# A change to a kernel

A Trainium2 kernel in raw Bass. Each change is traced through the code before it is run; then its result is given, and at the end why.

## The inputs

From the reference program:

~~~python
kernel_name = 'mk_seq_postln_d1_jaxref_r4_b59cee'
_drawn_inputs = setup_inputs
def setup_inputs(seed: int=0):
    np.random.seed(seed)
    _w = jnp.asarray
    def _L0_attn_setup():
        import jax, jax.numpy as jnp
        import numpy as np
        IN_FEATURES = 512
        HEAD_NUM = 64
        D = IN_FEATURES // HEAD_NUM
        SCALE = float(np.sqrt(D))
        key = jax.random.key(seed)
        ks = jax.random.split(key, 9)
        F = IN_FEATURES
        x = jax.random.normal(ks[0], (4, 256, F), dtype=jnp.float32)
        w = lambda k: jax.random.normal(k, (F, F), dtype=jnp.float32) * 0.02
        b = lambda k: jax.random.normal(k, (F,), dtype=jnp.float32) * 0.01
        return {'x': x, 'Wq': w(ks[1]), 'bq': b(ks[2]), 'Wk': w(ks[3]), 'bk': b(ks[4]), 'Wv': w(ks[5]), 'bv': b(ks[6]), 'Wo': w(ks[7]), 'bo': b(ks[8])}
    _L0_attn_in = _L0_attn_setup()
    def _L0_ffn_setup():
        import jax, jax.numpy as jnp
        import numpy as np
        TOPK = 6
        CAP = 256
        ROUTE_SCALE = 1.0
        key = jax.random.key(seed)
        k = jax.random.split(key, 6)
        B, T, C = (2, 512, 512)
        E, H, HS = (64, 64, 128)
        std = 0.01
        return {'x': jax.random.normal(k[0], (B, T, C), jnp.float32), 'w_gate': jax.random.normal(k[1], (C, E), jnp.float32) * std, 'w_shared_up': jax.random.normal(k[2], (C, 2 * HS), jnp.float32) * std, 'w_shared_down': jax.random.normal(k[3], (HS, C), jnp.float32) * std, 'w_up': jax.random.normal(k[4], (E, C, 2 * H), jnp.float32) * std, 'w_down': jax.random.normal(k[5], (E, H, C), jnp.float32) * std}
    _L0_ffn_in = _L0_ffn_setup()
    _d = {'L0_attn_x': _L0_attn_in['x'], 'L0_attn_Wq': _L0_attn_in['Wq'], 'L0_attn_bq': _L0_attn_in['bq'], 'L0_attn_Wk': _L0_attn_in['Wk'], 'L0_attn_bk': _L0_attn_in['bk'], 'L0_attn_Wv': _L0_attn_in['Wv'], 'L0_attn_bv': _L0_attn_in['bv'], 'L0_attn_Wo': _L0_attn_in['Wo'], 'L0_attn_bo': _L0_attn_in['bo'], 'L0_ffn_w_gate': _L0_ffn_in['w_gate'], 'L0_ffn_w_shared_up': _L0_ffn_in['w_shared_up'], 'L0_ffn_w_shared_down': _L0_ffn_in['w_shared_down'], 'L0_ffn_w_up': _L0_ffn_in['w_up'], 'L0_ffn_w_down': _L0_ffn_in['w_down']}
    _x0 = _d['L0_attn_x']
    _d['L0_attn_x'] = jax.random.normal(jax.random.fold_in(jax.random.key(seed), 1), (1, 2048, 512), dtype=_x0.dtype)
    del _x0
    return _d
def setup_inputs(seed=0):
    import zlib
    import numpy as np
    out = dict(_drawn_inputs(seed))
    spreads = {}
    factors = {'L0_attn_Wq': 8.0,
     'L0_attn_bq': 8.0,
     'L0_attn_Wk': 8.0,
     'L0_attn_bk': 8.0,
     'L0_attn_Wv': 7.693,
     'L0_attn_bv': 8.0,
     'L0_attn_Wo': 6.288,
     'L0_attn_bo': 5.907,
     'L0_ffn_w_gate': 8.0,
     'L0_ffn_w_shared_up': 8.0,
     'L0_ffn_w_shared_down': 8.0,
     'L0_ffn_w_up': 8.0,
     'L0_ffn_w_down': 8.0}
    for name, (base, spread) in spreads.items():
        noise = np.random.default_rng([zlib.crc32(name.encode()), seed]).standard_normal(out[name].shape)
        drawn = base * np.exp(spread * noise) if base else spread * noise
        out[name] = jnp.asarray(drawn.astype(out[name].dtype))
    for name, factor in factors.items():
        out[name] = (out[name] * factor).astype(out[name].dtype)
    return out
~~~

## The kernel

This version passes the check below. Parts that the changes do not touch are left out, as marked.

~~~python
from contextlib import ExitStack
import numpy as np
import concourse.bass as bass
from concourse import mybir
F32 = mybir.dt.float32
F32R = mybir.dt.float32r
BF16 = mybir.dt.bfloat16
U32 = mybir.dt.uint32
ALU = mybir.AluOpType
ACT = mybir.ActivationFunctionType
AX = mybir.AxisListType
P = 128
BANK = 512
class Counter:
    def __init__(self, handle):
        self.handle, self.count = handle, 0
    def add(self, n):
        self.count += n
        return (self, self.count)
class Queue:
    def __init__(self):
        self.ops, self.seen = [], {}
    def wait(self, *marks):
        for mark in marks:
            if mark is None:
                continue
            counter, value = mark
            if self.seen.get(id(counter), 0) < value:
                self.seen[id(counter)] = value
                self.ops.append(lambda e, h=counter.handle, v=value: e.wait_ge(h, v))
    def do(self, op, counter=None, by=1):
        if counter is None:
            self.ops.append(op)
            return None
        self.ops.append(lambda e, h=counter.handle: op(e).then_inc(h, by))
        return counter.add(by)
    def run(self, e):
        for op in self.ops:
            op(e)
def build(nc, x, Wq, bq, Wk, bk, Wv, bv, Wo, bo, w_gate, w_sup, w_sdown, w_up, w_down, out):
    _, T, C = x.shape
    D = 64
    H = C // D
    SCALE = float(np.sqrt(8.0))
    E = w_gate.shape[1]
    HE = w_down.shape[1]
    HS = w_sdown.shape[0]
    TOPK, CAP, EPS = 6, 256, 1e-5
    KC = C // P
    NT = T // P
    QC = 256
    QT = QC // P
    NCH = T // QC
    HALF = T // 2
    KT4 = T // P // 4
    SKIP = 1 << 17
    ctx = ExitStack()
    with ctx:
        def sb(name, shape, dt=F32, stack=ctx):
            return stack.enter_context(nc.sbuf_tensor(name, shape, dt))
        def counter(name):
            return Counter(ctx.enter_context(nc.semaphore(name)))
        def hbm(name, shape, dt=F32):
            return nc.dram_tensor(name, shape, dt).ap()
        q_hbm = hbm("q_hbm", (H // 2, 2, P, T))
        x1_hbm = hbm("x1_hbm", (T, C))
        disp_hbm = hbm("disp_hbm", (E * CAP, C))
        y_hbm = hbm("y_hbm", (E * CAP, C))
        slots = [ctx.enter_context(nc.psum_tensor(f"slot{i}", [P, 2 * BANK], F32)) for i in range(3)]
        pv_acc = ctx.enter_context(nc.psum_tensor("pv_acc", [P, BANK], F32))
        misc = ctx.enter_context(nc.psum_tensor("misc", [P, BANK], F32))
        slot_free = [[], [], []]
        slot_turn = [0]
        def take_slot():
            i = slot_turn[0] % 3
            slot_turn[0] += 1
            return i, slots[i]
        ident = sb("ident", [P, P])
        slot_of = sb("slot_of", [P, NT, TOPK], U32)
        weight_of = sb("weight_of", [P, NT, TOPK])
        half_neg = sb("half_neg", [P, 1])
        att = ExitStack()
        rows_first = ExitStack()
        stage = [sb(f"stage{i}", [P, 2, C], F32, rows_first) for i in range(NT // 2)]
        rows_first.close()
        k_stack = sb("k_stack", [P, H, T], F32R, att)
        early = ExitStack()
        raw_k = ExitStack()
# ... lines 89 to 92 left out
        w_raw += [sb(f"w_raw{i}", [P, KC, C], F32, early) for i in (1, 2)]
        q_hi.append(sb("q_hi1", [P, 2 * BANK], F32R, early))
        q_lo.append(sb("q_lo1", [P, 2 * BANK], F32R, early))
        x_lo = sb("x_lo", [P, NT, KC, P], F32R, early)
        early.close()
        v_pair = sb("v_pair", [P, NT, H, P], F32R, att)
        wo_sb = sb("wo_sb", [P, KC, C], F32, att)
        wg_sb = sb("wg_sb", [P, KC, E], F32, att)
        bo_all = sb("bo_all", [P, C], F32, att)
        before = sb("before", [P, P], BF16, att)
        ones_bf = sb("ones_bf", [P, P], BF16, att)
        iota_e = sb("iota_e", [P, E], F32, att)
        count_so_far = sb("count_so_far", [P, E], BF16, att)
        pro = ExitStack()
        x_hi = sb("x_hi", [P, NT, KC, P], F32R, pro)
        w_hi, w_lo = [None] * 2, [None] * 2
        w_hi[0], w_lo[0] = (sb(name, [P, KC, C], F32R, pro) for name in ("w_hi0", "w_lo0"))
        v_rows = ExitStack()
        bv_all = sb("bv_all", [P, C], F32, v_rows)
        v_gap = sb("v_gap", [P, C], F32, v_rows)
        v_plain = [sb(f"v_plain{i}", [P, 2, C], F32, v_rows) for i in range(2)]
        v_rows.close()
        w_hi[1], w_lo[1] = (sb(name, [P, KC, C], F32R, pro) for name in ("w_hi1", "w_lo1"))
        zeros = sb("zeros", [P, C // 2], F32, pro)
        bias_k = sb("bias_k", [P, KC], F32, pro)
        bias_q = sb("bias_q", [P, KC], F32, pro)
        pro.close()
        prob = sb("prob", [P, 2, QT, T], F32, att)
        p_hi = [sb(f"p_hi{i}", [P, 4, QC], F32R, att) for i in range(2)]
        p_lo = [sb(f"p_lo{i}", [P, 4, QC], F32R, att) for i in range(2)]
        q_stack = [sb(f"q_stack{i}", [P, 2, QC], F32R, att) for i in range(2)]
        row_min = sb("row_min", [P, 2, QT, 2], F32, att)
        row_sum = sb("row_sum", [P, 2, QT, 2], F32, att)
        row_inv = sb("row_inv", [P, QT], F32, att)
        scaled = sb("scaled", [P, QC], F32, att)
        moved = sb("moved", [P, QC], F32, att)
        feats = sb("feats", [P, H // 2, QC], F32, att)
        resid = [sb(f"resid{i}", [P, C], F32, att) for i in range(QT)]
        x1 = sb("x1", [P, C], F32, att)
        x1_t = sb("x1_t", [P, KC, P], F32, att)
        small = sb("small", [P, 20], F32, att)
        stats, top_sum, top_f = small[:, 0:6], small[:, 6:7], small[:, 7:13]
        mean_var, rstd = (small[:, 13:15], small[:, 15:17]), (small[:, 17:18], small[:, 18:19])
        score = sb("score", [P, E], F32, att)
        top = sb("top", [P, 8], F32, att)
        top_i = sb("top_i", [P, 8], U32, att)
        onehot = x1_t[:, 0:TOPK * E // P, :].rearrange("p a b -> p (a b)").rearrange("p (k e) -> p k e", e=E)
        picked = sb("picked", [P, E], BF16, att)
        place, over, slot_f = (x1_t[:, KC - 1, 8 * i:8 * i + TOPK] for i in range(3))
        scat = sb("scat", [P, TOPK], U32, att)
        att.close()
        NB, NY = 5, 3
        rows = [sb(f"rows{i}", [P, 2, C]) for i in range(NB)]
        up_w = [sb(f"up_w{i}", [P, KC, 2 * HE]) for i in range(NB)]
        down_w = [sb(f"down_w{i}", [HE, C]) for i in range(NB)]
        sup_w = sb("sup_w", [P, KC, 2 * HS])
        sdown_w = sb("sdown_w", [HS, C])
        rows_t = [sb(f"rows_t{i}", [P, KC, CAP]) for i in range(2)]
        gate_e = [sb(f"gate_e{i}", [P, CAP]) for i in range(2)]
        gate_g = [sb(f"gate_g{i}", [P, CAP]) for i in range(2)]
        hid = [sb(f"hid{i}", [P, CAP]) for i in range(2)]
        y_out = [sb(f"y_out{i}", [P, 2, C]) for i in range(NY)]
        base = sb("base", [P, NT, C])
        NG, NF = 24, 4
        got = [sb(f"got{i}", [P, C]) for i in range(NG)]
        f_stats = sb("f_stats", [P, 2, 6])
        f_mv = sb("f_mv", [P, NT, 2])
        f_rstd = sb("f_rstd", [P, NT])
        final = [sb(f"final{i}", [P, C]) for i in range(NF)]
        pe, act, dve, pool, sp = Queue(), Queue(), Queue(), Queue(), Queue()
        c_pe = {n: counter(f"pe_{n}") for n in ("fill", "scores", "turned", "pv", "misc")}
        c_act = {n: counter(f"act_{n}") for n in ("hi", "exp", "misc")}
        c_dve = {n: counter(f"dve_{n}") for n in ("min", "lo", "chain")}
        c_pool = {n: counter(f"pool_{n}") for n in ("const", "chain", "lo")}
        d = {n: counter(f"dma_{n}") for n in (
            "wk", "wq", "wv", "bias", "bv", "once", "zero", "qst0", "qst1", "moved", "feats", "resid0", "resid1", "sup", "x0", "x1", "x2", "x3", "x4", "x5", "x6", "x7",
            "q0", "q1", "st", "r0", "r1", "r2", "r3", "r4", "y0", "y1", "y2", "o0", "o1", "o2", "o3")}
        d_got = [counter(f"dma_got{i}") for i in range(NG)]
        def chain(op):
            dve.wait((c_dve["chain"], c_dve["chain"].count))
            return dve.do(op, c_dve["chain"])
        def pool_chain(op):
            pool.wait((c_pool["chain"], c_pool["chain"].count))
            return pool.do(op, c_pool["chain"])
        def bank_product(dst, pairs, start=True, stop=True):
            for n, (a, b) in enumerate(pairs[:-1]):
                pe.do(lambda e, a=a, b=b, n=n: e.matmul(dst, a, b, start=start and n == 0, stop=False))
            a, b = pairs[-1]
            return lambda e: e.matmul(dst, a, b, start=start and len(pairs) == 1, stop=stop)
# ... lines 182 to 196 left out
        def w_view(w):
            return w.rearrange("(k p) n -> p k n", p=P)
        x_rows = x.rearrange("b (g t p) n -> (b g) p t n", t=2, p=P)
        def load_x(groups):
            return [sp.do(lambda e, g=g: e.dma_start(stage[g][:, :, :], x_rows[g]), d[f"x{g}"], 16) for g in groups]
# ... lines 202 to 207 left out
        wv_in = sp.do(lambda e: e.dma_start(w_raw[2][:, :, :], w_view(Wv)), d["wv"], 16)
        def split_weights(i, landed, *free):
            act.wait(landed, *free)
            rounded = act.do(lambda e: e.activation(w_hi[i % 2][:, :, :], w_raw[i][:, :, :], ACT.Copy), c_act["hi"])
            dve.wait(rounded)
            return dve.do(lambda e: e.tensor_tensor(
                w_lo[i % 2][:, :, :], w_raw[i][:, :, :], w_hi[i % 2][:, :, :].bitcast(F32), ALU.subtract), c_dve["lo"])
        w_split = []
        for g in range(NT // 2):
# ... lines 217 to 231 left out
            x_split = dve.do(lambda e, view=view, tiles=tiles: e.tensor_tensor(
                x_lo[:, tiles, :, :], view, x_hi[:, tiles, :, :].bitcast(F32), ALU.subtract), c_dve["lo"])
            slot_free[i] = [x_split]
            if g == 4:
                w_split.append(split_weights(0, wk_in))
        sp.wait(zeros_ready)
        zero_row = zeros[:, :].unsqueeze(1).to_broadcast([P, 4, C // 2])
        disp_pieces = disp_hbm.rearrange("(g p t) (u n) -> g p (t u) n", p=P, t=2, u=2)
        zero_pieces = [lambda e, g=g: e.dma_start(disp_pieces[g], zero_row) for g in range(E * CAP // (P * 2))]
        def zero_some(count):
            for _ in range(count):
                if zero_pieces:
                    sp.do(zero_pieces.pop(0), d["zero"], 16)
        q_stored = [None] * 2
        def three_products(a, b):
            return [(a[0], b[0]), (a[0], b[1]), (a[1], b[0])]
        for n_w, (name, bias) in enumerate((("k", bias_k), ("q", bias_q))):
            for pair in range(H // 2):
                for g in range(T // (2 * BANK)):
# ... lines 251 to 260 left out
                    if name == "k":
                        zero_some(4)
                        for odd in range(2):
# ... lines 264 to 268 left out
                            slot_free[i] = [dve.do(lambda e, h=h, hi=hi, lo=lo, slot=slot, tok=tok, bias=bias, pair=pair:
                                                  e.scalar_tensor_tensor(
                                out=k_stack[lo, h, tok], in0=slot[hi, :], scalar=bias[hi, pair:pair + 1],
                                in1=k_stack[hi, h, tok].bitcast(F32), op0=ALU.add, op1=ALU.subtract), c_dve["lo"])]
                    else:
                        zero_some(2)
# ... lines 275 to 279 left out
                        slot_free[i] = [dve.do(lambda e, slot=slot, bias=bias, pair=pair, qh=qh, ql=ql: e.scalar_tensor_tensor(
                            out=ql[:, :], in0=slot[:, :], scalar=bias[:, pair:pair + 1],
                            in1=qh[:, :].bitcast(F32), op0=ALU.add, op1=ALU.subtract), c_dve["lo"])]
                        sp.wait(*slot_free[i])
                        for part, src in ((0, qh), (1, ql)):
                            q_stored[g % 2] = sp.do(lambda e, src=src, part=part, pair=pair, tok=tok: e.dma_start(
                                q_hbm[pair, part, :, tok], src[:, :].bitcast(F32)), d[f"qst{g % 2}"], 16)
                if (name, pair) == ("k", 0):
                    w_split.append(split_weights(1, wq_in))
            if name == "k":
                w_split.append(split_weights(2, wv_in, made))
                for a, b in ((wo_sb[:, :, :], w_view(Wo)), (wg_sb[:, :, :], w_view(w_gate)),
                             (bo_all[:, :], bo.partition_broadcast(P))):
# ... lines 293 to 296 left out
        for g in range(NT // 2):
# ... lines 298 to 317 left out
            for t in range(2):
                src = vp[:, t, :].rearrange("p (h c) -> p h c", h=H)
                op = (lambda e, g=g, t=t, src=src: e.tensor_tensor(
                    v_pair[:, 2 * g + t, :, D:P], src, v_pair[:, 2 * g + t, :, 0:D].bitcast(F32), ALU.subtract))
                v_split[g % 2].append(dve.do(op, c_dve["lo"]) if t else pool_chain(op))
        def phase_end():
            marks = [(c, c.count) for c in (*c_pe.values(), *c_act.values(), *c_dve.values(), *c_pool.values(),
                                            *d.values()) if c.count]
            for q in (pe, act, dve, pool, sp):
                q.wait(*marks)
        groups = [(c, h) for c in range(NCH) for h in range(H)]
        q_in, q_read = {}, [None] * 2
        lowest, exp_done, t_read, hi_done, lo_done, pv_read = {}, {}, {}, {}, {}, [None] * 2
        copy_read = {}
        misc_free = [None]
        pv_free = [None]
        def load_q(m):
            c, h = groups[m]
            sp.wait(q_read[m % 2])
            src = q_hbm[h // 2, :, (h % 2) * D:(h % 2 + 1) * D, c * QC:(c + 1) * QC].rearrange("s c q -> c s q")
            for half in (slice(0, D), slice(D, P)):
                q_in[m] = sp.do(lambda e, half=half: e.dma_start(q_stack[m % 2][half, :, :].bitcast(F32), src),
                                d[f"q{m % 2}"], 16)
        def scores(m, u):
            c, h = groups[m]
            half, j = divmod(u, QT)
            i, slot = take_slot()
            pe.wait(q_in[m])
# ... lines 346 to 359 left out
        def keep_scores(m, u, i, slot, made):
            half, j = divmod(u, QT)
            dve.wait(made, t_read.get((m - 2, half)), copy_read.get((m - 2, half)))
            first = 3.0e38 if half == 0 else row_min[:, m % 2, j, 0:1]
            if half:
                dve.wait((c_dve["min"], c_dve["min"].count))
            low = dve.do(lambda e: e.tensor_scalar(
                prob[:, m % 2, j, half * HALF:(half + 1) * HALF], slot[:, :], -1.0 / SCALE, first, ALU.mult, ALU.min,
                accum_out=row_min[:, m % 2, j, half:half + 1]), c_dve["min"])
            slot_free[i] = [low]
            lowest[m, j] = low
        def raise_exp(m, u):
            half, j = divmod(u, QT)
            act.wait(lowest[m, j])
            exp_done[m, j, half] = act.do(lambda e: e.activation(
                prob[:, m % 2, j, half * HALF:(half + 1) * HALF], prob[:, m % 2, j, half * HALF:(half + 1) * HALF],
                ACT.Exp, bias=row_min[:, m % 2, j, 1:2], scale=-1.0,
                accum_out=row_sum[:, m % 2, j, half:half + 1]), c_act["exp"])
        def turn(m, u):
            i, slot = take_slot()
            view = slot[:, :].rearrange("p (t q) -> p t q", t=4)
            pe.wait(*slot_free[i], *(exp_done[m, j, u // 2] for j in range(QT)))
            b = u % 2
            for t in range(4):
                for j in range(QT):
                    op = (lambda e, t=t, j=j: e.transpose(
                        view[:, t, j * P:(j + 1) * P], prob[:, m % 2, j, (4 * u + t) * P:(4 * u + t + 1) * P],
                        ident[:, :]))
                    if (t % 2, j) == (1, QT - 1):
                        made = pe.do(op, c_pe["turned"])
                    else:
# ... lines 391 to 396 left out
            if u % 2:
# ... lines 398 to 401 left out
                lo_done[b, 1] = copy_read[m, u // 2] = pool.do(lambda e, two=two: e.tensor_tensor(
                    p_lo[b][:, two, :], copy, p_hi[b][:, two, :].bitcast(F32), ALU.subtract), c_pool["lo"])
            t_read[m, u // 2] = made
            return i, view
        def split_lo(u, i, view):
            b = u % 2
            for half in range(2 - u % 2):
                dve.wait(hi_done[b, half])
                two = slice(2 * half, 2 * half + 2)
                lo_done[b, half] = dve.do(lambda e, two=two: e.tensor_tensor(
                    p_lo[b][:, two, :], view[:, two, :], p_hi[b][:, two, :].bitcast(F32), ALU.subtract), c_dve["lo"])
            slot_free[i] = [lo_done[b, 0], slot_free[i][0] if u % 2 else lo_done[b, 1]]
        def times_v(m, u):
# ... lines 415 to 429 left out
        inv_done = {}
        inverted = {}
        def invert_sums(m):
            dve.wait(*(exp_done[m, j, 1] for j in range(QT)))
            chain(lambda e: e.tensor_tensor(row_inv[:, :], row_sum[:, m % 2, :, 0], row_sum[:, m % 2, :, 1], ALU.add))
            inverted[m] = chain(lambda e: e.reciprocal(row_inv[:, :], row_inv[:, :]))
        def spread_inverse(m):
            pe.wait(inverted[m], misc_free[0])
            for j in range(QT):
                made = pe.do(lambda e, j=j: e.transpose(
                    misc[:, j * P:(j + 1) * P], row_inv[:, j:j + 1].to_broadcast([P, P]), ident[:, :]), c_pe["misc"])
            act.wait(made, feats_done.get(m - 1))
            inv_done[m] = act.do(lambda e: e.activation(scaled[:, :], misc[:, 0:QC], ACT.Copy), c_act["misc"])
            misc_free[0] = inv_done[m]
        feats_read, feats_done, moved_done = [None], {}, [None]
        def finish_group(m):
            dve.wait(inv_done[m], pv_read[1], moved_done[0])
            pv_free[0] = done = dve.do(lambda e: e.tensor_tensor(
                scaled[:, :], pv_acc[:, 0:QC], scaled[:, :], ALU.mult), c_dve["chain"])
            sp.wait(done)
            return done, sp.do(lambda e: e.dma_start(moved[0:D, :], scaled[D:P, :]), d["moved"], 16)
        def join_halves(m, done, lo_in):
            pair, odd = divmod(groups[m][1], 2)
            target = moved[0:D, :] if odd else feats[0:D, pair, :]
            pool.wait(done, lo_in, feats_read[0])
            moved_done[0] = feats_done[m] = pool_chain(lambda e: e.tensor_tensor(
                target, scaled[0:D, :], moved[0:D, :], ALU.add))
            if odd:
                sp.wait(feats_done[m])
                moved_done[0] = feats_done[m] = sp.do(lambda e: e.dma_start(
                    feats[D:P, pair, :], target), d["feats"], 16)
        x_tiles = x.rearrange("b (t p) n -> (b t) p n", p=P)
        x1_stored, scattered, counted = [None], [None], [None]
        scat_counters = [counter("dma_scat")]
        resid_free = [None] * QT
        resid_in, biased = {}, {}
        def load_resid(c):
            for j in range(QT):
                sp.wait(resid_free[j])
                resid_in[j] = sp.do(lambda e, j=j: e.dma_start(resid[j][:, :], x_tiles[c * QT + j]), d[f"resid{j}"], 16)
        def bias_resid(j):
            pool.wait(resid_in[j])
            biased[j] = pool_chain(lambda e: e.tensor_tensor(resid[j][:, :], resid[j][:, :], bo_all[:, :], ALU.add))
        def chunk_end(c):
            def steps(count):
                yield from [None] * (2 * count)
            def project(j):
                pe.wait(feats_done[c * H + H - 1], feats_done[c * H + H - 2], misc_free[0])
                made = pe.do(bank_product(misc[:, :], [
                    (feats[:, k, j * P:(j + 1) * P], wo_sb[:, k, :]) for k in range(KC)]), c_pe["misc"])
                feats_read[0] = made
                return made
            def add_resid(j, made):
                dve.wait(made, biased[j])
                misc_free[0] = chain(lambda e: e.tensor_tensor(resid[j][:, :], misc[:, :], resid[j][:, :], ALU.add))
            def measure(j):
                chain(lambda e: e.bn_stats(stats[:, :], resid[j][:, :]))
                chain(lambda e: e.bn_aggr(mean_var[j][:, :], stats[:, :]))
                return chain(lambda e: e.tensor_scalar(mean_var[j][:, 1:2], mean_var[j][:, 1:2], EPS, None, ALU.add))
            def root(j, var):
                pool.wait(var)
                return pool_chain(lambda e: e.tensor_tensor(rstd[j][:, :], mean_var[j][:, 1:2], half_neg[:, :], ALU.pow))
            def dispatch(t, j, rooted):
                dve.wait(rooted, scattered[0], x1_stored[0])
                normed = resid_free[j] = chain(lambda e: e.tensor_scalar(
                    x1[:, :], resid[j][:, :], mean_var[j][:, 0:1], rstd[j][:, 0:1], ALU.subtract, ALU.mult))
                sp.wait(normed)
                x1_stored[0] = sp.do(lambda e: e.dma_start(x1_hbm[t * P:(t + 1) * P, :], x1[:, :]), d["st"], 16)
                yield
                pe.wait(normed, misc_free[0])
                for k in range(KC):
                    made = pe.do(lambda e, k=k: e.transpose(
                        misc[:, k * P:(k + 1) * P], x1[:, k * P:(k + 1) * P], ident[:, :]), c_pe["misc"])
                yield
                act.wait(made, (c_dve["chain"], c_dve["chain"].count))
                misc_free[0] = flipped = act.do(lambda e: e.activation(
                    x1_t[:, :, :], misc[:, :].rearrange("p (k q) -> p k q", k=KC), ACT.Copy), c_act["misc"])
                yield
                pe.wait(flipped, misc_free[0])
                gated = made = pe.do(bank_product(misc[:, 0:E], [(x1_t[:, k, :], wg_sb[:, k, :]) for k in range(KC)]),
                                     c_pe["misc"])
                yield
                act.wait(made, (c_dve["chain"], c_dve["chain"].count))
                misc_free[0] = raised = act.do(lambda e: e.activation(score[:, :], misc[:, 0:E], ACT.Exp, scale=-1.0),
                                               c_act["misc"])
                yield from steps(1)
                dve.wait(raised)
                chain(lambda e: e.tensor_scalar(score[:, :], score[:, :], 1.0, None, ALU.add))
                chain(lambda e: e.reciprocal(score[:, :], score[:, :]))
                yield from steps(1)
                chain(lambda e: e.max(top[:, :], score[:, :]))
                chain(lambda e: e.max_index(top_i[:, :], top[:, :], score[:, :]))
                chain(lambda e: e.tensor_copy(top_f[:, :], top_i[:, 0:TOPK]))
                yield from steps(1)
                dve.wait(gated)
                chain(lambda e: e.tensor_tensor(
                    onehot[:, :, :], iota_e[:, :].unsqueeze(1).to_broadcast([P, TOPK, E]),
                    top_f[:, :].unsqueeze(2).to_broadcast([P, TOPK, E]), ALU.is_equal))
                yield from steps(1)
                dve.wait(counted[0])
                mask = chain(lambda e: e.tensor_reduce(
                    picked[:, :], onehot[:, :, :].rearrange("p k e -> p e k"), AX.X, ALU.max))
                yield
                pe.wait(mask, misc_free[0], counted[0])
                made = pe.do(bank_product(misc[:, 0:E], [
                    (before[:, :], picked[:, :]), (ones_bf[:, :], count_so_far[:, :])]), c_pe["misc"])
                yield
                pool.wait(made, mask)
                counted[0] = pool_chain(lambda e: e.tensor_tensor(
                    count_so_far[:, :], count_so_far[:, :], picked[:, :], ALU.add))
                dve.wait(made)
                misc_free[0] = chain(lambda e: e.tensor_tensor(
                    onehot[:, :, :], onehot[:, :, :], misc[:, 0:E].unsqueeze(1).to_broadcast([P, TOPK, E]), ALU.mult))
                yield from steps(1)
                chain(lambda e: e.tensor_reduce(place[:, :], onehot[:, :, :], AX.X, ALU.add))
                yield from steps(1)
                chain(lambda e: e.tensor_scalar(over[:, :], place[:, :], float(CAP), float(SKIP), ALU.is_ge, ALU.mult))
                chain(lambda e: e.scalar_tensor_tensor(out=slot_f[:, :], in0=top_f[:, :], scalar=float(CAP),
                                                       in1=place[:, :], op0=ALU.mult, op1=ALU.add))
                to_go = chain(lambda e: e.tensor_tensor(scat[:, :], slot_f[:, :], over[:, :], ALU.add))
                pool.wait(to_go, normed, (d["zero"], d["zero"].count))
                for k in range(TOPK):
                    scattered[0] = pool.do(lambda e, k=k: e.indirect_dma_start(
                        disp_hbm, bass.IndirectOffsetOnAxis(scat[:, k:k + 1], 0), x1[:, :], None,
                        bounds_check=E * CAP - 1, oob_is_err=False), scat_counters[0], 16)
                    if k == 1:
                        chain(lambda e: e.tensor_scalar(over[:, :], place[:, :], float(CAP - 1), None, ALU.min))
                        chain(lambda e: e.scalar_tensor_tensor(
                            out=slot_of[:, t, :], in0=top_f[:, :], scalar=float(CAP), in1=over[:, :],
                            op0=ALU.mult, op1=ALU.add))
                        chain(lambda e: e.tensor_reduce(top_sum[:, :], top[:, 0:TOPK], AX.X, ALU.add))
                    if k == 3:
                        chain(lambda e: e.reciprocal(top_sum[:, :], top_sum[:, :]))
                        chain(lambda e: e.tensor_scalar(top[:, 0:TOPK], top[:, 0:TOPK], top_sum[:, 0:1], None, ALU.mult))
                        chain(lambda e: e.scalar_tensor_tensor(
                            out=weight_of[:, t, :], in0=place[:, :], scalar=float(CAP), in1=top[:, 0:TOPK],
                            op0=ALU.is_lt, op1=ALU.mult))
                    if k % 2:
                        yield from steps(1)
            yield from steps(2)
            yield
            made = project(0)
            yield
            add_resid(0, made)
            yield from steps(1)
            var = measure(0)
            yield
            made = project(1)
            yield
            add_resid(1, made)
            rooted = root(0, var)
            yield from steps(1)
            rooted, rooted_1 = rooted, root(1, measure(1))
            yield from dispatch(c * QT, 0, rooted)
            yield from steps(1)
            yield from dispatch(c * QT + 1, 1, rooted_1)
        side_work = []
        def side_step():
            while side_work:
                try:
                    next(side_work[0])
                    return
                except StopIteration:
                    side_work.pop(0)
        sp.wait(added, (d["qst0"], d["qst0"].count), (d["qst1"], d["qst1"].count))
        load_q(0)
        load_q(1)
        phase_end()
        pe.wait(once_in)
        pool.wait(once_in)
        STEPS, LAG = 4, 6
        later = []
        last = len(groups) * STEPS
        for s in range(last + LAG + 2):
            m, u = divmod(s - LAG, STEPS)
            mv, uv = divmod(s - LAG - 1, STEPS)
            if 0 <= s - LAG < last:
                turned_quad = turn(m, u)
            if s < last:
                made_scores = scores(s // STEPS, s % STEPS)
                if s % STEPS == STEPS - 1 and s // STEPS + 2 < len(groups):
                    load_q(s // STEPS + 2)
            side_step()
            if 0 <= s - LAG < last:
                split_lo(u, *turned_quad)
            if LAG < s <= last + LAG:
                times_v(mv, uv)
                if uv == STEPS - 1:
                    later.append((s + 1, lambda mv=mv, halves=finish_group(mv): join_halves(mv, *halves)))
                    chunk, head = groups[mv]
                    if head == H - 3:
                        load_resid(chunk)
                        later.append((s + 2, lambda: bias_resid(0)))
                        later.append((s + 4, lambda: bias_resid(1)))
                    if head == H - 1:
                        side_work.append(chunk_end(chunk))
            if s < last:
                keep_scores(s // STEPS, s % STEPS, *made_scores)
            if 3 <= s < last + 3:
                raise_exp(*divmod(s - 3, STEPS))
            if 0 <= s - LAG < last and u == 1:
                invert_sums(m)
            for due, step in [x for x in later if x[0] == s]:
                step()
            side_step()
            if 0 <= s - LAG < last and u == 2:
                spread_inverse(m)
        phase_end()
        sup_in = None
        for a, b in ((sup_w[:, :, :], w_view(w_sup)), (sdown_w[:, :], w_sdown)):
            sup_in = sp.do(lambda e, a=a, b=b: e.dma_start(a, b), d["sup"], 16)
        x1_rows = x1_hbm.rearrange("(g t p) n -> g p t n", t=2, p=P)
        disp_rows = disp_hbm.rearrange("(g t p) n -> g p t n", t=2, p=P)
        y_rows = y_hbm.rearrange("(g t p) n -> g p t n", t=2, p=P)
        items = [("shared", g) for g in range(NT // 2)] + [("expert", e) for e in range(E)]
        rows_in, rows_done, turned_in, up_done, hid_done = {}, {}, {}, {}, {}
        y_stored = [None] * NY
        up_bank, up_free = [pv_acc, misc], [pv_free[0], None]
        def load_rows(n):
            kind, g = items[n]
            b = n % NB
            if n >= NB:
                sp.wait(*rows_done[n - NB])
            src = x1_rows if kind == "shared" else disp_rows
            if kind == "expert":
                sp.do(lambda e: e.dma_start(up_w[b][:, :, :], w_up[g].rearrange("(k p) n -> p k n", p=P)), d[f"r{b}"], 16)
                sp.do(lambda e: e.dma_start(down_w[b][:, :], w_down[g]), d[f"r{b}"], 16)
                sp.wait(scattered[0])
            else:
                sp.wait(x1_stored[0])
            rows_in[n] = sp.do(lambda e: e.dma_start(rows[b][:, :, :], src[g]), d[f"r{b}"], 16)
        def flip_rows(n):
# ... lines 662 to 677 left out
        def up(n):
# ... lines 679 to 689 left out
            else:
                bank = up_bank[o]
                pe.wait(up_free[o])
                up_done[n] = made = pe.do(bank_product(bank[:, 0:CAP], [
                    (up_w[b][:, k, :], rt[:, k, :]) for k in range(KC)]), c_pe["fill"])
                rows_done[n].append(made)
                width, gate, value = HE, bank[0:HE, 0:CAP], bank[HE:2 * HE, 0:CAP]
            act.wait(made, hid_done.get(n - 2))
            bent = act.do(lambda e: e.activation(gate_e[o][0:width, :], gate, ACT.Tanh, scale=0.5), c_act["exp"])
            dve.wait(bent, down_done.get(n - 2))
            chain(lambda e: e.scalar_tensor_tensor(out=gate_g[o][0:width, :], in0=gate_e[o][0:width, :], scalar=1.0,
                                                   in1=gate, op0=ALU.add, op1=ALU.mult))
            hid_done[n] = chain(lambda e: e.scalar_tensor_tensor(
                out=hid[o][0:width, :], in0=gate_g[o][0:width, :], scalar=0.5, in1=value, op0=ALU.mult, op1=ALU.mult))
            if kind == "shared":
                slot_free[i] = [hid_done[n]]
# ... lines 706 to 708 left out
        def down(n):
# ... lines 710 to 718 left out
            down_done[n] = made
            rows_done[n].append(made)
            if kind == "shared":
                dve.wait(made)
# ... lines 723 to 725 left out
                slot_free[i] = [added]
                rows_done[n].append(added)
                return
            dve.wait(made, y_stored[y])
# ... lines 730 to 735 left out
        N = len(items)
        AHEAD, SIDE = NB - 1, 4
        CLEAR = NCH - 1
        def beside(count):
            for _ in range(count):
                side_step()
# ... lines 742 to 760 left out
        pool.wait(*((c, c.count) for c in (*c_pe.values(), *c_act.values(), *c_dve.values(), *c_pool.values())))
        got_free, got_in = [None] * NG, {}
        out_tiles = out.rearrange("b (t p) n -> (b t) p n", p=P)
        def gather(t):
            for k in range(TOPK):
                for u in (t, t + 1):
                    g = (u * TOPK + k) % NG
                    pool.wait(got_free[g])
                    got_in[u, k] = pool.do(lambda e, g=g, k=k, u=u: e.indirect_dma_start(
                        got[g][:, :], None, y_hbm, bass.IndirectOffsetOnAxis(slot_of[:, u, k:k + 1], 0),
                        bounds_check=E * CAP - 1, oob_is_err=False), d_got[g], 16)
        def add_up(t, t2):
            summed = {t: (c_dve["chain"], c_dve["chain"].count)}
            summed[t2] = summed[t]
            for k in range(TOPK):
                for u in (t, t2):
                    g = (u * TOPK + k) % NG
                    dve.wait(got_in[u, k], summed[u])
                    got_free[g] = summed[u] = dve.do(lambda e, g=g, k=k, u=u: e.scalar_tensor_tensor(
                        out=base[:, u, :], in0=got[g][:, :], scalar=weight_of[:, u, k:k + 1], in1=base[:, u, :],
                        op0=ALU.mult, op1=ALU.add), c_dve["chain"])
            for u in (t, t2):
                chain(lambda e, u=u: e.bn_stats(f_stats[:, u % 2, :], base[:, u, :]))
                chain(lambda e, u=u: e.bn_aggr(f_mv[:, u, :], f_stats[:, u % 2, :]))
            return chain(lambda e: e.tensor_scalar(f_mv[:, t:t + 2, 1], f_mv[:, t:t + 2, 1], EPS, None, ALU.add))
        def take_root(t, var):
            pool.wait(var)
            return pool_chain(lambda e: e.tensor_tensor(
                f_rstd[:, t:t + 2], f_mv[:, t:t + 2, 1], half_neg[:, :].to_broadcast([P, 2]), ALU.pow))
        def store_normed(t, root):
            for u in (t, t + 1):
                b = u % NF
                dve.wait(root, (d[f"o{b}"], d[f"o{b}"].count))
                normed = dve.do(lambda e, u=u, b=b: e.tensor_scalar(
                    final[b][:, :], base[:, u, :], f_mv[:, u, 0:1], f_rstd[:, u:u + 1], ALU.subtract, ALU.mult),
                    c_dve["chain"])
                sp.wait(normed)
                sp.do(lambda e, u=u, b=b: e.dma_start(out_tiles[u], final[b][:, :]), d[f"o{b}"], 16)
        gather(0)
        var = None
        for t in range(0, NT, 2):
            if t:
                root = take_root(t - 2, var)
            if t + 2 < NT:
                gather(t + 2)
            var = add_up(t, t + 1)
            if t:
                store_normed(t - 2, root)
        store_normed(NT - 2, take_root(NT - 2, var))
        sp.wait(*((c, c.count) for c in (*d.values(), *d_got, *scat_counters)))
        block = ctx.enter_context(nc.Block())
# ... lines 812 to 816 left out
_INS = ["L0_attn_x", "L0_attn_Wq", "L0_attn_bq", "L0_attn_Wk", "L0_attn_bk", "L0_attn_Wv", "L0_attn_bv",
        "L0_attn_Wo", "L0_attn_bo", "L0_ffn_w_gate", "L0_ffn_w_shared_up", "L0_ffn_w_shared_down",
        "L0_ffn_w_up", "L0_ffn_w_down"]
_OUTS = [((1, 2048, 512), "float32")]
def kernel(**inputs):
    import concourse.bacc as _bacc
    from concourse.bass_utils import run_bass_kernel_spmd as _run
    nc = _bacc.Bacc("TRN2", target_bir_lowering=False, num_devices=1)
    arrays, args = {}, []
    for name in _INS:
# ... lines 827 to 831 left out
        args.append(nc.dram_tensor(f"in_{name}", a.shape, mybir.dt.from_np(a.dtype), kind="ExternalInput").ap())
    for i, (shape, dtype) in enumerate(_OUTS):
        dt = mybir.dt.from_np(np.dtype(dtype))
        args.append(nc.dram_tensor(f"out_{i}", shape, dt, kind="ExternalOutput").ap())
# ... lines 836 to 839 left out
~~~

## The check

Each version is built for the chip and then run in the instruction-level simulator with its race detector on. The run must end, and the outputs must be finite and agree with the reference within bounds. A version can fail by a data race, a semaphore race, a deadlock, NaN or inf, wrong values, a read of memory that it has not written, or a refusal by the build. The simulator fills memory that was never written with NaN and refuses most reads of bytes that still belong to an earlier tile. The race detector takes semaphore waits and drains, with what follows from them, as order. Queue order serves between TensorE's matmuls and transposes, except in the row-tile case below; on another engine it does not order a compute instruction's write after an earlier compute instruction's read, whatever the distance. It also counts as data races, when nothing orders them, two engines on one PSUM bank and 32-partition quadrant, reads included; two matmuls from different row tiles of one tiling mode into one bank and quadrant; and two Pool instructions in which different Q7 cores both read or both write the same 16 partitions, the cores being counted from each operand's start partition. A wait on an engine's compute instruction covers its earlier compute instructions. Most reads of SBUF or PSUM bytes last written under another tensor's name are refused, padding included.

## Change 1, to the kernel above

~~~diff
--- before.py
+++ after.py
@@ -1,4 +1,5 @@
 from contextlib import ExitStack
+from itertools import zip_longest
 import numpy as np
 import concourse.bass as bass
 from concourse import mybir
@@ -128,17 +129,16 @@
         moved = sb("moved", [P, QC], F32, att)
         feats = sb("feats", [P, H // 2, QC], F32, att)
         resid = [sb(f"resid{i}", [P, C], F32, att) for i in range(QT)]
-        x1 = sb("x1", [P, C], F32, att)
         x1_t = sb("x1_t", [P, KC, P], F32, att)
-        small = sb("small", [P, 20], F32, att)
+        small = sb("small", [P, 40], F32, att)
         stats, top_sum, top_f = small[:, 0:6], small[:, 6:7], small[:, 7:13]
+        place, over, slot_f = (small[:, 19 + 7 * i:19 + 7 * i + TOPK] for i in range(3))
         mean_var, rstd = (small[:, 13:15], small[:, 15:17]), (small[:, 17:18], small[:, 18:19])
         score = sb("score", [P, E], F32, att)
         top = sb("top", [P, 8], F32, att)
         top_i = sb("top_i", [P, 8], U32, att)
         onehot = x1_t[:, 0:TOPK * E // P, :].rearrange("p a b -> p (a b)").rearrange("p (k e) -> p k e", e=E)
         picked = sb("picked", [P, E], BF16, att)
-        place, over, slot_f = (x1_t[:, KC - 1, 8 * i:8 * i + TOPK] for i in range(3))
         scat = sb("scat", [P, TOPK], U32, att)
         att.close()
         NB, NY = 5, 3
@@ -461,11 +461,11 @@
         x_tiles = x.rearrange("b (t p) n -> (b t) p n", p=P)
         x1_stored, scattered, counted = [None], [None], [None]
         scat_counters = [counter("dma_scat")]
-        resid_free = [None] * QT
+        resid_free = [[]] * QT
         resid_in, biased = {}, {}
         def load_resid(c):
             for j in range(QT):
-                sp.wait(resid_free[j])
+                sp.wait(*resid_free[j])
                 resid_in[j] = sp.do(lambda e, j=j: e.dma_start(resid[j][:, :], x_tiles[c * QT + j]), d[f"resid{j}"], 16)
         def bias_resid(j):
             pool.wait(resid_in[j])
@@ -490,11 +490,12 @@
                 pool.wait(var)
                 return pool_chain(lambda e: e.tensor_tensor(rstd[j][:, :], mean_var[j][:, 1:2], half_neg[:, :], ALU.pow))
             def dispatch(t, j, rooted):
-                dve.wait(rooted, scattered[0], x1_stored[0])
-                normed = resid_free[j] = chain(lambda e: e.tensor_scalar(
-                    x1[:, :], resid[j][:, :], mean_var[j][:, 0:1], rstd[j][:, 0:1], ALU.subtract, ALU.mult))
+                dve.wait(rooted)
+                x1 = resid[j]
+                normed = chain(lambda e: e.tensor_scalar(
+                    x1[:, :], x1[:, :], mean_var[j][:, 0:1], rstd[j][:, 0:1], ALU.subtract, ALU.mult))
                 sp.wait(normed)
-                x1_stored[0] = sp.do(lambda e: e.dma_start(x1_hbm[t * P:(t + 1) * P, :], x1[:, :]), d["st"], 16)
+                stored = x1_stored[0] = sp.do(lambda e: e.dma_start(x1_hbm[t * P:(t + 1) * P, :], x1[:, :]), d["st"], 16)
                 yield
                 pe.wait(normed, misc_free[0])
                 for k in range(KC):
@@ -529,6 +530,7 @@
                 dve.wait(counted[0])
                 mask = chain(lambda e: e.tensor_reduce(
                     picked[:, :], onehot[:, :, :].rearrange("p k e -> p e k"), AX.X, ALU.max))
+                yield from steps(1)
                 yield
                 pe.wait(mask, misc_free[0], counted[0])
                 made = pe.do(bank_product(misc[:, 0:E], [
@@ -541,8 +543,10 @@
                 misc_free[0] = chain(lambda e: e.tensor_tensor(
                     onehot[:, :, :], onehot[:, :, :], misc[:, 0:E].unsqueeze(1).to_broadcast([P, TOPK, E]), ALU.mult))
                 yield from steps(1)
+                dve.wait(scattered[0])
                 chain(lambda e: e.tensor_reduce(place[:, :], onehot[:, :, :], AX.X, ALU.add))
-                yield from steps(1)
+                yield
+                yield "x1_t is free"
                 chain(lambda e: e.tensor_scalar(over[:, :], place[:, :], float(CAP), float(SKIP), ALU.is_ge, ALU.mult))
                 chain(lambda e: e.scalar_tensor_tensor(out=slot_f[:, :], in0=top_f[:, :], scalar=float(CAP),
                                                        in1=place[:, :], op0=ALU.mult, op1=ALU.add))
@@ -564,6 +568,7 @@
                         chain(lambda e: e.scalar_tensor_tensor(
                             out=weight_of[:, t, :], in0=place[:, :], scalar=float(CAP), in1=top[:, 0:TOPK],
                             op0=ALU.is_lt, op1=ALU.mult))
+                    resid_free[j] = [scattered[0], stored]
                     if k % 2:
                         yield from steps(1)
             yield from steps(2)
@@ -579,10 +584,16 @@
             add_resid(1, made)
             rooted = root(0, var)
             yield from steps(1)
-            rooted, rooted_1 = rooted, root(1, measure(1))
-            yield from dispatch(c * QT, 0, rooted)
-            yield from steps(1)
-            yield from dispatch(c * QT + 1, 1, rooted_1)
+            var = measure(1)
+            first = dispatch(c * QT, 0, rooted)
+            for said in first:
+                yield
+                if said:
+                    break
+                if var:
+                    rooted, var = root(1, var), None
+            for _ in zip_longest(first, dispatch(c * QT + 1, 1, rooted)):
+                yield
         side_work = []
         def side_step():
             while side_work:
@@ -617,10 +628,10 @@
                 if uv == STEPS - 1:
                     later.append((s + 1, lambda mv=mv, halves=finish_group(mv): join_halves(mv, *halves)))
                     chunk, head = groups[mv]
-                    if head == H - 3:
-                        load_resid(chunk)
-                        later.append((s + 2, lambda: bias_resid(0)))
-                        later.append((s + 4, lambda: bias_resid(1)))
+                    if head == H - 2:
+                        later.append((s + 1, lambda chunk=chunk: load_resid(chunk)))
+                        later.append((s + 4, lambda: bias_resid(0)))
+                        later.append((s + 5, lambda: bias_resid(1)))
                     if head == H - 1:
                         side_work.append(chunk_end(chunk))
             if s < last:
~~~

### Trace

1. The diff in its order.
 - An import of `zip_longest`.
 - SBUF: `x1` (2 KiB) is removed and `small` grows from 20 to 40 columns; `place, over, slot_f` move from `x1_t[:, KC-1]` to `small`.
 - `resid_free` holds lists, and `load_resid` waits on all marks of a list.
 - `dispatch`: normalises `resid[j]` in place, drops the DVE waits on `scattered[0]` and `x1_stored[0]`, and names its store mark `stored` (semaphore `dma_st`).
 - Two yields are added after `mask`; `dve.wait(scattered[0])` now precedes the `place` reduce; a yield carrying a string follows it.
 - `resid_free[j] = [scattered[0], stored]` is set in the scatter loop.
 - `chunk_end`: `root(1, ...)` moves into a loop, and the tail of tile 0 is interleaved with tile 1.
 - `load_resid` and `bias_resid` are scheduled later.

2. Space and columns. `place` is columns 19-24, `over` 26-31, `slot_f` 33-38, and the width is 40. `rstd` ends at column 18 and `top_f` is 7-12, so nothing overlaps. The attention set shrinks by 2048 - 80 = 1968 bytes. Each new range is written first: `place` by the reduce, `over` and `slot_f` by the chained operations after it. Does the shift push `x1_t` or `small` under phase-two tensors while side work is outstanding? Those two sit after `k_stack` (64 KiB), `v_pair` (64), `prob` (32) and more, near 200 KiB of the attention region. The phase-two set ends near 161 KiB. No overlap arises.

3. Side-step numbering. Let n=0 be the first call of `chunk_end`, which is the second `side_step` of step S; odd n is then the first `side_step` of an s. `steps(2)` plus one yield gives n=0..4. After that come project(0) at 5, add_resid(0) at 6, measure(0) at 8, project(1) at 9, add_resid(1) and root(0) at 10, and measure(1) with tile 0's normalisation at 12. Tile 0 continues with transposes 13, copy 14, gate 15, Exp 16, sigmoid 18, max 20, onehot 22, mask 24, count matmul 27, multiply 28, `place` 30 and the string at 31. Can `spread_inverse`, which follows the even call, write `misc` between a product and its reader? Every producer (5, 9, 13, 15, 27) is odd and its reader is the next even call, so `misc_free[0]` is current. The two added yields keep that parity.

4. Interleaving. At n=32 tile 0 issues scatters 0-1 and tile 1 normalises. Tile 0's scatters 2-3 come at 34 and 4-5 at 36. Tile 1's transposes are at 33, copy 34, gate 35, Exp 36, max 40, `place` 50, scatters 52/54/56, and the end is at 58. Does tile 1 overwrite `top`, `top_f` or `over` while tile 0 needs them? Tile 0's last DVE use is `weight_of` at n=34, and tile 1 first writes `top` at 40; both are in `chain`, which waits for the previous operation. `score` is rewritten by ACT at 36 behind `(c_dve["chain"], count)`, after tile 0's max operations. The `x1_t` copy at 34 waits on the same counter, which covers the `place` reduce.

5. `scat` and `dma_scat`. Tile 1 writes `scat` after `dve.wait(scattered[0])` at n=50, whose value is tile 0's sixth scatter, 96 in the first chunk. Pool issues tile 1's scatters after `to_go`, which follows that wait. So no tile 1 increment can occur before 96 is reached by tile 0's own increments. A later wait for 96 has a single meaning.

6. `root(1, var)` runs at n=13 once. `first` bound tile 0's `rooted` when the generator was created, and tile 1 receives the new one. `var` is a tuple and is set to None after use. Pool reads `mean_var[1]` after its mark. This holds.

7. `resid` scheduling. The load is traced at S+29 of the previous chunk's count, before that step's call n=58. Tile 1's last `resid_free[1]` is set at n=56, in step S+28, so the final marks exist. Biases are traced at the new S and S+1; add_resid reads `biased[0]` at S+3 and `biased[1]` at S+5. PE's transposes of `resid[j]` precede the scatters through copy, gate, Exp and `to_go`, so the scatter mark covers them.

8. The store semaphore. The quoted line is `stored = x1_stored[0] = sp.do(... e.dma_start(x1_hbm[...], x1[:, :]), d["st"], 16)`. In chunk 0 tile 0's store raises `dma_st` to 16 and tile 1's to 32. Before the change, `dve.wait(rooted, scattered[0], x1_stored[0])` made tile 1's normalisation wait for 16, and SP waited on `normed` before the second store, so the stores were serialised. What orders them now? The second store's SP wait is `normed` of tile 1. That DVE operation waits for `rooted` and the chain. The chain holds tile 0's compute up to the `top_sum` reduce and an earlier `scattered[0]`, but no mark of `dma_st`. PE, ACT and Pool take no `dma_st` mark in `dispatch` either. SP's own order only fixes when the DMAs are issued.

9. Who waits on it? `load_resid(1)` runs `sp.wait(*resid_free[0])`, that is `dma_scat` ≥ 96 and `dma_st` ≥ 16, then loads into `resid[0]`. For j=1 it waits for `dma_scat` ≥ 192 and `dma_st` ≥ 32. By then both stores have been issued, at n=12 and n=32. Is the 16 met only by tile 0's store? Tile 1's store adds up to 16 as well, from whichever engines finish. The Trainium skill, "DMA: Bandwidth & Descriptors", states that with two DMAs in flight sharing one semaphore a wait for the earlier one's count can be filled by the later one's increments, and that completion on one issuing engine is not FIFO. Does the scatter mark help? Scatter completion shows that tile 0 was normalised and scattered; it says nothing about the store to `x1_hbm`. Nothing closes this.

10. Middle and last trips. In chunk 3 the stores reach 112 and 128, and `load_resid(4)` waits for 112 with both possibly in flight. The last load, for chunk 7, uses chunk 6's marks, 208 and 224, in the same form. In chunk 0 the lists are empty, so the first ambiguous wait is at the chunk 1 load. The shared items wait on `x1_stored[0]`; lines between are left out, but the fault does not need them.

11. Weighing. Space, column, parity, `scat`, `top` and `misc` suspicions close. The remaining fault is certain in structure on every schedule: `dma_st` ≥ 16 can be met by increments of two unordered stores. That wait is there to keep the `resid[0]` load from overwriting bytes that the first store still reads. In simulated time the first store would finish long before, so values would probably stay right, and the semaphore check is the one expected to speak first. The forecast is a semaphore race on `dma_st`.

Verdict before the run: it fails with a semaphore race (chance of passing: 14 in 100).

### Result

The version passed the check.

## Why change 1 passed

A near version failed with a data race:

~~~text
RaceCondition: Single-core race (core 0)
WRITE(resid1) without proper synchronization with prior op READ(resid1) that updates dma_scat to 192, but this WRITE only waited on dma_scat >= 96. Both are SDMA packets (numbered per (queue, engine) ring, over the whole run, in the order their producers registered them): prior is packets on SWDGE queue 0 (qPoolDynamic) engines 0,1,2,3,4,5,6,7,8,9,10,11,12,13,14,15 (#11 on engine 0); current is packets on HWDGE queue of SP (qSPDynamicHW) engines 0,1,2,3,4,5,6,7,8,9,10,11,12,13,14,15 (#162 on engine 0): different DMA queues, and nothing but a waited semaphore orders packets across queues. Remed [cut]
[cut]
~~~

From that version to this one:

~~~diff
--- before.py
+++ after.py
@@ -569,7 +569,7 @@
                             out=weight_of[:, t, :], in0=place[:, :], scalar=float(CAP), in1=top[:, 0:TOPK],
                             op0=ALU.is_lt, op1=ALU.mult))
+                    resid_free[j] = [scattered[0], stored]
                     if k % 2:
                         yield from steps(1)
-                resid_free[j] = [scattered[0], stored]
             yield from steps(2)
             yield
~~~

The tight place is the hand-over of `resid[1]` to the next chunk's load. `load_resid` reads the Python list when it is traced, so `resid_free[1]` must already hold tile 1's final scatter mark.

Let S be the step that appends `chunk_end`, and n=0 its second `side_step`. The next head H-2 finishes at S+28, so the load is traced at S+29, between calls n=57 and n=58. Tile 1's sixth scatter is traced at n=56. Here `resid_free[j] = [scattered[0], stored]` stands before `yield from steps(1)`, so the list holds `dma_scat` 192 at n=56.

In the near version the line followed the `k` loop, behind two more yields, and ran at n=58. The list for j=1 was still empty in chunk 0. SP had waited only for `resid[0]`'s 96, hence "only waited on dma_scat >= 96" against a read that "updates dma_scat to 192".

The message gives the deciding rule: across DMA queues only a waited semaphore orders packets. The Trainium skill's DMA page agrees that nothing but the completion semaphore gives that order.

On a chip. No chip run of this version is shown, and a pass in the simulator leaves that open.

The trace in hindsight. Steps 8 to 10 went wrong, and step 11 repeated the error when it called the fault "certain in structure on every schedule". "Nothing closes this" rested on looking only for a direct `dma_st` mark inside `dispatch`. An indirect order exists.

Tile 0's store is traced at S+6. `finish_group` at S+8 issues the `moved` DMA later on SP, and `join_halves` makes Pool wait for its full count. `finish_group` at S+12 runs `dve.wait(inv_done[m], pv_read[1], moved_done[0])`, ahead of tile 1's normalisation at S+16, on which the second store waits.

Both DMAs span a multiple of 16 partitions (128 and 64), so both use all 16 engines. The DMA page says a semaphore increment lands only after every earlier write from that engine. So in chunks 0 to 6, whose marks `load_resid` uses, the first store, its increments included, has landed before the second is issued. That the checker credits this path is likely; no message shows it.

Step 7 was right: it placed the final mark at n=56, before the load at S+29, but step 11 did not rank that one-step margin as the riskiest place.

To carry over. When a software-pipelined trace stores marks in Python variables, compare the exact call that assigns each mark with the one that reads it. Before calling two DMAs on one semaphore unordered, follow the waits through other engines and through later DMAs on the same rings.
